# Segment sum: accumulation semaphore primed by one and its waits moved up; the stage-by-stage driver replaced by a list of parts

A Trainium2 kernel in raw Bass, reviewed for correctness before it was run.

## The reference

~~~python
import numpy as np
import jax
import jax.numpy as jnp
def _softmax(x, axis=-1):
    return jax.nn.softmax(x, axis=axis)
def _gelu(x):
    return jax.nn.gelu(x, approximate=True)
def _silu(x):
    return jax.nn.silu(x)
def _sigmoid(x):
    return jax.nn.sigmoid(x)
def _layernorm(x, axis=-1, eps=1e-05):
    m = jnp.mean(x, axis=axis, keepdims=True)
    v = jnp.var(x, axis=axis, keepdims=True)
    return (x - m) / jnp.sqrt(v + eps)
def _scatter_add(tgt, idx, src, axis=0):
    return tgt.at[idx].add(src)
def _segment_sum(src, seg, n):
    return jax.ops.segment_sum(src, seg, n)
kernel_name = 'mk_gnn_ffn_d2_gnn_r32_798d24'
def setup_inputs(seed: int=0):
    np.random.seed(seed)
    _w = jnp.asarray
    def _rec_inputs():
        import jax
        import jax.numpy as jnp
        _gk = jax.random.key(seed)
        x = -0.0002117 + 1 * jax.random.normal(jax.random.fold_in(_gk, 1), (3125, 256), jnp.float32)
        _s = jax.random.randint(jax.random.fold_in(_gk, 2), (25000,), 0, 3125, jnp.int32)
        _d = jax.random.randint(jax.random.fold_in(_gk, 3), (25000,), 0, 3125, jnp.int32)
        _loop = jnp.arange(3125, dtype=jnp.int32)
        src = jnp.concatenate([_s, _d, _loop])
        dst = jnp.concatenate([_d, _s, _loop])
        _o = jnp.argsort(dst, stable=True)
        src = src[_o]
        dst = dst[_o]
        edge_type_20 = jax.random.randint(jax.random.fold_in(_gk, 12), (53125,), 0, 20, jnp.int32)
        edge_weight1 = jax.random.uniform(jax.random.fold_in(_gk, 13), (53125, 1), jnp.float32, 0.0, 0.999998)
        return (x, src, dst, edge_type_20, edge_weight1)
    x, src, dst, edge_type_20, edge_weight1 = _rec_inputs()
    def _L0_gnn_setup():
        import jax, jax.numpy as jnp
        import numpy as np
        N_NODES = 3125
        N_EDGES = 100000
        D_IN = 256
        D_OUT = 256
        key = jax.random.key(seed)
        k1, k2, k3, k4 = jax.random.split(key, 4)
        x = jax.random.normal(k1, (N_NODES, D_IN), dtype=jnp.float32)
        edge_row = jax.random.randint(k2, (N_EDGES,), 0, N_NODES, dtype=jnp.int32)
        edge_col = jax.random.randint(k3, (N_EDGES,), 0, N_NODES, dtype=jnp.int32)
        bound = float(np.sqrt(6.0 / D_IN))
        weight = jax.random.uniform(k4, (D_IN, D_OUT), dtype=jnp.float32, minval=-bound, maxval=bound)
        bias = jnp.zeros((D_OUT,), dtype=jnp.float32)
        return {'x': x, 'edge_row': edge_row, 'edge_col': edge_col, 'weight': weight, 'bias': bias}
    _L0_gnn_all = _L0_gnn_setup()
    _L0_gnn_in = {k: v for k, v in _L0_gnn_all.items() if k in ('weight', 'bias')}
    del _L0_gnn_all
    def _L0_ffn_setup():
        import math
        import jax, jax.numpy as jnp
        import numpy as np
        CAPACITY_FACTOR = 1.25
        TOP_K = 2
        LN_EPS = 1e-05
        def _layer_norm(x, gamma, beta):
            mu = jnp.mean(x, axis=-1, keepdims=True)
            var = jnp.var(x, axis=-1, keepdims=True)
            return (x - mu) * jax.lax.rsqrt(var + LN_EPS) * gamma + beta
        key = jax.random.key(seed)
        ks = jax.random.split(key, 4)
        B, S, D, F, E = (8, 128, 256, 512, 8)
        x = jax.random.normal(ks[0], (B, S, D), dtype=jnp.float32)
        Wr = jax.random.normal(ks[1], (D, E), dtype=jnp.float32) / np.sqrt(D)
        br = jnp.zeros((E,), jnp.float32)
        W1 = jax.random.normal(ks[2], (E, D, F), dtype=jnp.float32) / np.sqrt(D)
        b1 = jnp.zeros((E, F), jnp.float32)
        W2 = jax.random.normal(ks[3], (E, F, D), dtype=jnp.float32) / np.sqrt(F)
        b2 = jnp.zeros((E, D), jnp.float32)
        gamma = jnp.ones((D,), jnp.float32)
        beta = jnp.zeros((D,), jnp.float32)
        return {'x': x, 'Wr': Wr, 'br': br, 'W1': W1, 'b1': b1, 'W2': W2, 'b2': b2, 'gamma': gamma, 'beta': beta}
    _L0_ffn_all = _L0_ffn_setup()
    _L0_ffn_in = {k: v for k, v in _L0_ffn_all.items() if k in ('Wr', 'br', 'W1', 'b1', 'W2', 'b2', 'gamma', 'beta')}
    del _L0_ffn_all
    def _L1_gnn_setup():
        import jax, jax.numpy as jnp
        import numpy as np
        N_NODES = 10000
        N_EDGES = 10000
        NUM_RELS = 20
        IN_FEAT = 256
        OUT_FEAT = 256
        key = jax.random.key(seed)
        k1, k2, k3, k4, k5, k6 = jax.random.split(key, 6)
        h = jax.random.normal(k1, (N_NODES, IN_FEAT), dtype=jnp.float32)
        gain = float(np.sqrt(2.0))
        limit = gain * float(np.sqrt(6.0 / (IN_FEAT + OUT_FEAT)))
        weight = jax.random.uniform(k2, (NUM_RELS, IN_FEAT, OUT_FEAT), dtype=jnp.float32, minval=-limit, maxval=limit)
        norm = jax.random.uniform(k3, (N_EDGES, 1), dtype=jnp.float32)
        edge_src = jax.random.randint(k4, (N_EDGES,), 0, N_NODES, dtype=jnp.int32)
        edge_dst = jax.random.randint(k5, (N_EDGES,), 0, N_NODES, dtype=jnp.int32)
        rel_type = jax.random.randint(k6, (N_EDGES,), 0, NUM_RELS, dtype=jnp.int32)
        return {'h': h, 'weight': weight, 'norm': norm, 'edge_src': edge_src, 'edge_dst': edge_dst, 'rel_type': rel_type}
    _L1_gnn_all = _L1_gnn_setup()
    _L1_gnn_in = {k: v for k, v in _L1_gnn_all.items() if k in ('weight',)}
    del _L1_gnn_all
    def _L1_ffn_setup():
        import jax, jax.numpy as jnp
        import numpy as np
        C = 256
        HID = 1024
        E = 8
        TEMP = 1.0
        key = jax.random.key(seed)
        ks = jax.random.split(key, 7)
        x = jax.random.normal(ks[0], (8, 512, C), dtype=jnp.float32)
        W1 = jax.random.normal(ks[1], (C, HID), dtype=jnp.float32) * 0.02
        b1 = jnp.zeros((HID,), dtype=jnp.float32)
        Wg = jax.random.normal(ks[2], (HID, E), dtype=jnp.float32) * 0.02
        bg = jnp.zeros((E,), dtype=jnp.float32)
        Wd = jax.random.normal(ks[3], (E, HID, C), dtype=jnp.float32) * 0.02
        bd = jnp.zeros((E, C), dtype=jnp.float32)
        return {'x': x, 'W1': W1, 'b1': b1, 'Wg': Wg, 'bg': bg, 'Wd': Wd, 'bd': bd}
    _L1_ffn_all = _L1_ffn_setup()
    _L1_ffn_in = {k: v for k, v in _L1_ffn_all.items() if k in ('W1', 'b1', 'Wg', 'bg', 'Wd', 'bd')}
    del _L1_ffn_all
    return {'x': x, 'src': src, 'dst': dst, 'edge_type_20': edge_type_20, 'edge_weight1': edge_weight1, 'L0_gnn_weight': _L0_gnn_in['weight'], 'L0_gnn_bias': _L0_gnn_in['bias'], 'L0_ffn_Wr': _L0_ffn_in['Wr'], 'L0_ffn_br': _L0_ffn_in['br'], 'L0_ffn_W1': _L0_ffn_in['W1'], 'L0_ffn_b1': _L0_ffn_in['b1'], 'L0_ffn_W2': _L0_ffn_in['W2'], 'L0_ffn_b2': _L0_ffn_in['b2'], 'L0_ffn_gamma': _L0_ffn_in['gamma'], 'L0_ffn_beta': _L0_ffn_in['beta'], 'L1_gnn_weight': _L1_gnn_in['weight'], 'L1_ffn_W1': _L1_ffn_in['W1'], 'L1_ffn_b1': _L1_ffn_in['b1'], 'L1_ffn_Wg': _L1_ffn_in['Wg'], 'L1_ffn_bg': _L1_ffn_in['bg'], 'L1_ffn_Wd': _L1_ffn_in['Wd'], 'L1_ffn_bd': _L1_ffn_in['bd']}
def reference(x, src, dst, edge_type_20, edge_weight1, L0_gnn_weight, L0_gnn_bias, L0_ffn_Wr, L0_ffn_br, L0_ffn_W1, L0_ffn_b1, L0_ffn_W2, L0_ffn_b2, L0_ffn_gamma, L0_ffn_beta, L1_gnn_weight, L1_ffn_W1, L1_ffn_b1, L1_ffn_Wg, L1_ffn_bg, L1_ffn_Wd, L1_ffn_bd):
    import jax
    import jax.numpy as jnp
    def _L0_gnn_ref(x, edge_row, edge_col, weight, bias):
        import jax, jax.numpy as jnp
        import numpy as np
        N_NODES = 3125
        N_EDGES = 100000
        D_IN = 256
        D_OUT = 256
        support = x @ weight
        gathered = jnp.take(support, edge_col, axis=0)
        out = jax.ops.segment_sum(gathered, edge_row, num_segments=N_NODES)
        return out + bias
    def _L0_ffn_ref(x, Wr, br, W1, b1, W2, b2, gamma, beta):
        import math
        import jax, jax.numpy as jnp
        import numpy as np
        CAPACITY_FACTOR = 1.25
        TOP_K = 2
        LN_EPS = 1e-05
        def _layer_norm(x, gamma, beta):
            mu = jnp.mean(x, axis=-1, keepdims=True)
            var = jnp.var(x, axis=-1, keepdims=True)
            return (x - mu) * jax.lax.rsqrt(var + LN_EPS) * gamma + beta
        B, S, D = x.shape
        E = Wr.shape[1]
        N = B * S
        K = TOP_K
        logits = jnp.mean(x, axis=1) @ Wr + br
        routing_weights = jax.nn.softmax(logits, axis=-1)
        capacity = float(math.ceil(N * CAPACITY_FACTOR / E))
        expected_loads = routing_weights.sum(axis=0) * (N / B)
        scale = jnp.where(expected_loads > capacity, capacity / expected_loads, 1.0)
        routing_weights = jax.nn.softmax(routing_weights * scale, axis=-1)
        rw_tok = jnp.broadcast_to(routing_weights[:, None, :], (B, S, E)).reshape(N, E)
        top_w, top_i = jax.lax.top_k(rw_tok, K)
        top_w = jax.nn.softmax(top_w, axis=-1)
        xf = x.reshape(N, D)
        h = jax.nn.gelu(jnp.einsum('nd,edf->enf', xf, W1) + b1[:, None, :], approximate=False)
        y = jnp.einsum('enf,efd->end', h, W2) + b2[:, None, :]
        w_dense = jnp.zeros((N, E), x.dtype).at[jnp.arange(N)[:, None], top_i].add(top_w)
        out = jnp.einsum('ne,end->nd', w_dense, y).reshape(B, S, D)
        out = _layer_norm(out + x, gamma, beta)
        return out
    def _L1_gnn_ref(h, weight, norm, edge_src, edge_dst, rel_type):
        import jax, jax.numpy as jnp
        import numpy as np
        N_NODES = 10000
        N_EDGES = 10000
        NUM_RELS = 20
        IN_FEAT = 256
        OUT_FEAT = 256
        h_all = jnp.einsum('ni,rio->nro', h, weight)
        msg = h_all[edge_src, rel_type] * norm
        agg = jax.ops.segment_sum(msg, edge_dst, num_segments=h.shape[0])
        return jax.nn.relu(agg)
    def _L1_ffn_ref(x, W1, b1, Wg, bg, Wd, bd):
        import jax, jax.numpy as jnp
        import numpy as np
        C = 256
        HID = 1024
        E = 8
        TEMP = 1.0
        orig_shape = x.shape
        xf = x.reshape(-1, orig_shape[-1])
        H = jax.nn.gelu(xf @ W1 + b1, approximate=False)
        probs = jax.nn.softmax((H @ Wg + bg) / TEMP, axis=-1)
        assign = jnp.argmax(probs, axis=-1)
        out = jnp.zeros_like(xf)
        for e in range(Wd.shape[0]):
            y = H @ Wd[e] + bd[e]
            sel = (assign == e)[:, None]
            out = out + jnp.where(sel, probs[:, e:e + 1] * y, 0.0)
        return out.reshape(orig_shape)
    x = x + _L0_gnn_ref(_layernorm(x, axis=-1), src, dst, L0_gnn_weight, L0_gnn_bias)
    x = x + _L0_ffn_ref(_layernorm(x, axis=-1)[None], L0_ffn_Wr, L0_ffn_br, L0_ffn_W1, L0_ffn_b1, L0_ffn_W2, L0_ffn_b2, L0_ffn_gamma, L0_ffn_beta)[0]
    x = x + _L1_gnn_ref(_layernorm(x, axis=-1), L1_gnn_weight, edge_weight1, src, dst, edge_type_20)
    x = x + _L1_ffn_ref(_layernorm(x, axis=-1)[None], L1_ffn_W1, L1_ffn_b1, L1_ffn_Wg, L1_ffn_bg, L1_ffn_Wd, L1_ffn_bd)[0]
    return x
_drawn_inputs = setup_inputs
def setup_inputs(seed=0):
    import zlib
    import numpy as np
    out = dict(_drawn_inputs(seed))
    spreads = {'L0_gnn_bias': (0.0, 0.46),
     'L0_ffn_br': (0.0, 0.1),
     'L0_ffn_b1': (0.0, 0.8),
     'L0_ffn_b2': (0.0, 0.8),
     'L0_ffn_gamma': (1.0, 0.2),
     'L0_ffn_beta': (0.0, 0.53),
     'L1_ffn_b1': (0.0, 0.8),
     'L1_ffn_bg': (0.0, 0.8),
     'L1_ffn_bd': (0.0, 0.8)}
    factors = {'L0_ffn_Wr': 8.0, 'L1_ffn_W1': 8.0, 'L1_ffn_Wg': 8.0, 'L1_ffn_Wd': 8.0}
    for name, (base, spread) in spreads.items():
        noise = np.random.default_rng([zlib.crc32(name.encode()), seed]).standard_normal(out[name].shape)
        drawn = base * np.exp(spread * noise) if base else spread * noise
        out[name] = jnp.asarray(drawn.astype(out[name].dtype))
    for name, factor in factors.items():
        out[name] = (out[name] * factor).astype(out[name].dtype)
    return out
~~~

## The kernel before

This version passed the check below.

Parts that the change does not touch are left out, as marked.

~~~python
from contextlib import ExitStack
import concourse.bass as bass
from concourse import mybir
F32 = mybir.dt.float32
I32 = mybir.dt.int32
ALU = mybir.AluOpType
ACT = mybir.ActivationFunctionType
AX = mybir.AxisListType
P = 128
N = 3125
D = 256
KD = D // P
NT = -(-N // P)
LAST = N - (NT - 1) * P
U = 5
IT = NT // U
NP = NT * P
E = 53125
CH = 4
GE = CH * P
NG = -(-E // GE)
ELAST = E - (NG - 1) * GE
RING = 4
R = 20
RS = 2
SW = R * D // RS
NE = 8
F0, F1 = 512, 1024
K0, K1 = F0 // P, F1 // P
ST = (N - NE) // P + NE
SC = 4
EPS = 1e-5
CAP = float(-(-N * 5 // (4 * NE)))
assert NT == U * IT and NG % RING == 0 and ST % (2 * SC) == 0
def build(nc, x, src, dst, rel, ew, wg, bias, wr, br, w1, b1, w2, b2, gamma, beta,
          wrel, v1, c1, vg, cg, wd, bd, out):
    ctx = ExitStack()
    def sb(name, shape, dt=F32):
        return ctx.enter_context(nc.sbuf_tensor(name, shape, dt))
    def sem(name):
        return ctx.enter_context(nc.semaphore(name))
    def ds(i, n):
        return bass.ds(i, n)
    def scratch(part):
        def run():
            with ExitStack() as own:
                part(lambda name, shape, dt=F32: own.enter_context(nc.sbuf_tensor(name, shape, dt)))
        return run
    support_d = nc.dram_tensor("support_d", (N, D), F32).ap()
    rel_d = nc.dram_tensor("rel_d", (N, R * D), F32).ap()
    rel_rows = rel_d.rearrange("n (r d) -> (n r) d", r=R)
    sorted_d = nc.dram_tensor("sorted_d", (ST * P, D), F32).ap()
    y_d = nc.dram_tensor("y_d", (ST * P, D), F32).ap()
    x_all = sb("x_all", [P, NT, D])
    agg_or_xT = sb("agg_or_xT", [P, NT * D])
    agg = agg_or_xT[:, :].rearrange("p (t d) -> p t d", t=NT)
    xT_all = agg_or_xT[:, :].rearrange("p (k n) -> p k n", k=KD)
    arena = sb("arena", [P, NE * K1 * D])
# ... lines 59 to 94 left out
    b2c = sb("b2c", [P, D])
    src_i = sb("src_i", [P, CH, NG], I32)
    srcrel_i = sb("srcrel_i", [P, CH, NG], I32)
    dst_f = sb("dst_f", [P, CH, NG])
    ew_f = sb("ew_f", [P, CH, NG])
# ... lines 100 to 103 left out
    bank = [ctx.enter_context(nc.psum_tensor(f"bank{i}", [P, 512], F32)) for i in range(8)]
    def tslot(u):
        return bank[u % 3][:, 0:D]
    s_wrel, s_wd, s_v1, s_bd = sem("wrel_loaded"), sem("wd_loaded"), sem("v1_loaded"), sem("bd_loaded")
    s_zero = sem("sorted_d_zeroed")
    class Chain:
# ... lines 110 to 115 left out
    def rsqrt(link, y, v, t):
        link(nc.vector.tensor_scalar(t.bitcast(I32), v.bitcast(I32), 1, None, ALU.logical_shift_right))
        link(nc.vector.tensor_scalar(y.bitcast(I32), t.bitcast(I32), -1.0, float(0x5F3759DF), ALU.mult, ALU.add))
        for _ in range(3):
# ... lines 120 to 122 left out
            link(nc.vector.tensor_tensor(y, y, t, ALU.mult))
    def load_and_constants():
        s_x, s_small, s_const = sem("x_loaded"), sem("small_loaded"), sem("const_step")
        s_ci, s_pad = sem("iota_written"), sem("x_padding_zeroed")
        with nc.Block() as block:
            @block.sync
            def _(sp):
                sp.dma_start(x_all[:, 0:NT - 1, :], x[0:(NT - 1) * P, :].rearrange("(t p) d -> p t d", p=P))\
                    .then_inc(s_x, 16)
                sp.wait_ge(s_pad, 1)
                sp.dma_start(x_all[0:LAST, NT - 1, :], x[(NT - 1) * P:N, :]).then_inc(s_x, 16)
                sp.dma_start(wg_s[:, :, :], wg.rearrange("(k p) n -> p k n", p=P)).then_inc(s_small, 16)
                sp.dma_start(vg_s[:, :, :], vg.rearrange("(k p) n -> p k n", p=P)).then_inc(s_small, 16)
# ... lines 136 to 138 left out
                sp.dma_start(c1_s[:, :], c1.rearrange("(k p) -> p k", p=P),
                             allow_slow_non_contiguous=True).then_inc(s_small, 16)
                for tile, vec in ((bias_s, bias), (gamma_s, gamma), (beta_s, beta), (cg_s, cg)):
                    sp.dma_start(tile[:, :], vec.partition_broadcast(P)).then_inc(s_small, 16)
# ... lines 143 to 157 left out
            def _(dve):
                nc.vector.memset(x_all[:, NT - 1, :], 0.0).then_inc(s_pad, 1)
                dve.wait_ge(s_ci, 2)
                nc.vector.tensor_copy(iota_row[:, :], iota_i[:, :])
                nc.vector.tensor_copy(tile_base[:, :], base_i[:, :])
    @scratch
    def edges(own):
        raw = arena[:, 0:3 * GE].bitcast(I32).rearrange("p (a n) -> p a n", a=3)
        ef = arena[:, 3 * GE:7 * GE].rearrange("p (a n) -> p a n", a=4)
        SRC, SRCREL, DST, EW = range(4)
# ... lines 168 to 171 left out
        s_f, s_t, s_tab, s_ev = sem("edge_rows_ready"), sem("edges_transposed"), sem("spans_summed"), sem("edge_copies")
        with nc.Block() as block:
            @block.sync
            def _(sp):
                sp.wait_ge(s_pad, 3)
# ... lines 177 to 186 left out
            def _(dve):
# ... lines 188 to 205 left out
                dve.wait_ge(s_t, 4)
                nc.vector.tensor_copy(src_i[:, :, :].rearrange("p j g -> p (j g)"), bank[SRC][:, 0:CH * NG])
                nc.vector.tensor_copy(srcrel_i[:, :, :].rearrange("p j g -> p (j g)"), bank[SRCREL][:, 0:CH * NG])
                nc.vector.tensor_copy(dst_f[:, :, :].rearrange("p j g -> p (j g)"), bank[DST][:, 0:CH * NG])
                nc.vector.tensor_copy(ew_f[:, :, :].rearrange("p j g -> p (j g)"), bank[EW][:, 0:CH * NG])
# ... lines 211 to 213 left out
            def _(pe):
# ... lines 215 to 220 left out
                pe.wait_ge(s_f, 2)
                nc.tensor.matmul(bank[4][0:1, 0:NG], tiles[0:NG, 2:3], before[0:NG, 0:NG], start=True, stop=True)
                nc.tensor.matmul(bank[4][0:1, NG:2 * NG], tiles[0:NG, 0:1], ident[0:NG, 0:NG], start=True, stop=True)
                nc.tensor.matmul(bank[4][0:1, 2 * NG:3 * NG], tiles[0:NG, 2:3], ident[0:NG, 0:NG],
                                 start=True, stop=True).then_inc(s_tab, 1)
    def join_stats(link, st, m, v, t):
        link(nc.vector.tensor_tensor(m, st[:, :, 1], st[:, :, 4], ALU.add))
# ... lines 228 to 233 left out
    def row_stats(dve, tag):
        s_bn, s_st = sem(f"{tag}_bn_stats"), sem(f"{tag}_stat_step")
        with dve.Fori(0, IT) as it:
            for u in range(U):
                w = it * U + u
                nc.vector.bn_stats(stat[:, ds(w, 1), :].rearrange("p a s -> p (a s)"),
                                   x_all[:, ds(w, 1), :].rearrange("p a d -> p (a d)")).then_inc(s_bn, 1)
        dve.wait_ge(s_bn, NT)
        link = Chain(dve, s_st)
# ... lines 243 to 247 left out
    def transposes(u):
        for k in range(KD):
            last = nc.tensor.transpose(tslot(u)[:, k * P:(k + 1) * P], xn[:, u, k * P:(k + 1) * P], ident[:, :])
        return last
    def support():
        s_xn, s_T, s_xT, s_mm = sem("p1_xn_ready"), sem("p1_transposed"), sem("p1_xT_ready"), sem("p1_product")
        s_row, s_out = sem("p1_rows_ready"), [sem(f"p1_rows_stored{u}") for u in range(U)]
        rows = hT[:, 0:2, :].rearrange("p a b -> p (a b)").rearrange("p (u d) -> p u d", u=U)
        with nc.Block() as block:
            @block.vector
            def _(dve):
                row_stats(dve, "p1")
                def tile(it, u, first):
                    w = it * U + u
                    if not first:
                        dve.wait_ge(s_T, w - U + 1)
                    normalise(xn[:, u, :], x_all, w).then_inc(s_xn, 1)
                def rows_of(it, u, first):
                    w = it * U + u
# ... lines 267 to 269 left out
                    nc.vector.tensor_copy(rows[:, u, :], bank[3 + u][:, 0:D]).then_inc(s_row, 1)
                    nc.vector.tensor_tensor(x_all[:, ds(w, 1), :], x_all[:, ds(w, 1), :],
                                            bias_s[:, None, :], ALU.add)
                def one_pass(it, first):
                    for u in range(U):
                        tile(it, u, first)
                    for u in range(U):
                        rows_of(it, u, first)
                one_pass(0, True)
                with dve.Fori(1, IT) as it:
                    one_pass(it, False)
            @block.tensor
            def _(pe):
                def one_pass(it, first):
                    for v in range(U + 1):
# ... lines 285 to 290 left out
                        if v > 0:
# ... lines 292 to 299 left out
                            last.then_inc(s_mm, 1)
                one_pass(0, True)
                with pe.Fori(1, IT) as it:
                    one_pass(it, False)
            @block.scalar
            def _(act):
                def one_pass(it, first):
                    for u in range(U):
# ... lines 308 to 311 left out
                        nc.scalar.copy(xT[:, u, :, :].rearrange("p k n -> p (k n)"), tslot(u)).then_inc(s_xT, 1)
                one_pass(0, True)
                with act.Fori(1, IT) as it:
                    one_pass(it, False)
            @block.sync
            def _(sp):
                with sp.Fori(0, IT - 1) as it:
                    for u in range(U):
                        w = it * U + u
                        sp.wait_ge(s_row, w + 1)
                        sp.dma_start(support_d[ds(w * P, P), :], rows[:, u, :]).then_inc(s_out[u], 16)
                for u in range(U):
                    w = (IT - 1) * U + u
                    n = min(P, N - w * P)
                    sp.wait_ge(s_row, w + 1)
                    sp.dma_start(support_d[w * P:w * P + n, :], rows[0:n, u, :]).then_inc(s_out[u], 16)
                for u in range(U):
                    sp.wait_ge(s_out[u], 16 * IT)
    def segment_sum(tag, table, index, weighted, acc):
        s_idx, s_got = sem(f"{tag}_indices_ready"), [sem(f"{tag}_rows_gathered{s}") for s in range(RING)]
        s_used, s_hot, s_sum = sem(f"{tag}_group_used"), sem(f"{tag}_onehot_ready"), sem(f"{tag}_step_summed")
        s_go = sem(f"{tag}_gathers_started")
        s_acc, s_rel, s_ew = sem(f"{tag}_step_added"), sem(f"{tag}_dst_rel_ready"), sem(f"{tag}_weights_ready")
        passes = NG // RING
        with nc.Block() as block:
            @block.scalar
            def _(act):
                def group(it, s, first):
                    g = it * RING + s
                    if not first:
                        act.wait_ge(s_used, g - RING + 1)
                    nc.scalar.copy(idx_slot[:, s, :], index[:, :, ds(g, 1)].rearrange("p j a -> p (j a)"))\
                        .then_inc(s_idx, 1)
                for s in range(RING):
                    group(0, s, True)
                with act.Fori(1, passes) as it:
                    for s in range(RING):
                        group(it, s, False)
            @block.gpsimd
            def _(pool):
                with pool.Fori(0, passes) as it:
                    for s in range(RING):
                        pool.wait_ge(s_idx, it * RING + s + 1)
                        pool.sem_inc(s_go, 1)
                        for j in range(CH):
                            nc.gpsimd.indirect_dma_start(
                                out=ring[:, s, j, :], out_offset=None, in_=table,
                                in_offset=bass.IndirectOffsetOnAxis(ap=idx_slot[:, s, j:j + 1], axis=0),
                            ).then_inc(s_got[s], 16)
            @block.vector
            def _(dve):
                with dve.Fori(0, passes) as it:
                    for s in range(RING):
                        g = it * RING + s
                        step0 = dve.value_load(spans[0:1, 0, ds(g, 1)], min_val=0, max_val=NG * NT)
                        tile0 = dve.value_load(spans[0:1, 1, ds(g, 1)], min_val=0, max_val=NT - 1)
                        count = dve.value_load(spans[0:1, 2, ds(g, 1)], min_val=1, max_val=NT)
                        if weighted:
                            nc.vector.tensor_copy(ew_slot[:, :], ew_f[:, :, ds(g, 1)].rearrange("p j a -> p (j a)"))\
                                .then_inc(s_ew, 1)
                        with dve.Fori(0, count) as i:
                            w = nc.s_assert_within(tile0 + i, 0, NT - 1, skip_runtime_bounds_check_because=
                                                   "a group's tiles end at that of its greatest destination")
                            step = step0 + i
                            nc.vector.tensor_scalar(dst_rel[:, :], dst_f[:, :, ds(g, 1)].rearrange("p j a -> p (j a)"),
                                                    tile_base[:, ds(w, 1)], None, ALU.subtract).then_inc(s_rel, 1)
                            dve.wait_ge(s_rel, step + 1)
                            if weighted:
                                dve.wait_ge(s_ew, g + 1)
                            for j in range(CH):
                                last = nc.vector.tensor_scalar(
                                    onehot[:, j, :], iota_row[:, :], dst_rel[:, j:j + 1],
                                    ew_slot[:, j:j + 1] if weighted else 1.0, ALU.is_equal, ALU.mult)
                            last.then_inc(s_hot, 1)
                            dve.wait_ge(s_sum, step + 1)
                            dve.wait_ge(s_acc, step)
                            nc.vector.tensor_tensor(acc[:, ds(w, 1), :], acc[:, ds(w, 1), :],
                                                    bank[0][:, None, 0:D], ALU.add).then_inc(s_acc, 1)
                        nc.vector.nop().then_inc(s_used, 1)
            @block.tensor
            def _(pe):
                with pe.Fori(0, passes) as it:
                    for s in range(RING):
                        g = it * RING + s
                        step0 = pe.value_load(spans[0:1, 0, ds(g, 1)], min_val=0, max_val=NG * NT)
                        count = pe.value_load(spans[0:1, 2, ds(g, 1)], min_val=1, max_val=NT)
                        with pe.Fori(0, count) as i:
                            step = step0 + i
                            pe.wait_ge(s_got[s], 16 * CH * (it + 1))
                            pe.wait_ge(s_hot, step + 1)
                            pe.wait_ge(s_acc, step)
                            for j in range(CH):
                                last = nc.tensor.matmul(bank[0][:, 0:D], onehot[:, j, :], ring[:, s, j, :],
                                                        start=(j == 0), stop=(j == CH - 1))
                            last.then_inc(s_sum, 1)
    def transposed_norm(tag):
        s_xn, s_T, s_xT = sem(f"{tag}_xn_ready"), sem(f"{tag}_transposed"), sem(f"{tag}_xT_ready")
        with nc.Block() as block:
            @block.vector
            def _(dve):
                row_stats(dve, tag)
                for u in range(U):
                    normalise(xn[:, u, :], x_all, u).then_inc(s_xn, 1)
                with dve.Fori(1, IT) as it:
                    for u in range(U):
                        w = it * U + u
                        dve.wait_ge(s_T, w - U + 1)
                        normalise(xn[:, u, :], x_all, w).then_inc(s_xn, 1)
            @block.tensor
            def _(pe):
                def tile(w, u, first):
                    pe.wait_ge(s_xn, w + 1)
                    if not first or u >= 2:
                        pe.wait_ge(s_xT, w - 1)
                    transposes(u).then_inc(s_T, 1)
                for u in range(U):
                    tile(u, u, True)
                with pe.Fori(1, IT) as it:
                    for u in range(U):
                        tile(it * U + u, u, False)
            @block.scalar
            def _(act):
                with act.Fori(0, IT) as it:
                    for u in range(U):
                        w = it * U + u
                        act.wait_ge(s_T, w + 1)
                        nc.scalar.copy(xT_all[:, :, ds(w * P, P)], tslot(u).rearrange("p (k n) -> p k n", k=KD))\
                            .then_inc(s_xT, 1)
    idx2 = sb("idx2", [1, 2], I32)
    w_pair = sb("w_pair", [P, 2])
    @scratch
    def routing(own):
        col = own("rt_col", [P, KD])
        rt = own("rt_rows", [1, 10, NE])
        sc = own("rt_scalars", [1, 12])
        wd8 = own("rt_wd8", [NE, P])
        s_mean, s_lg, s_step, s_idx = sem("rt_mean"), sem("rt_logits"), sem("rt_step"), sem("rt_experts_known")
        s_exp, s_w, s_e, s_b = sem("rt_exp_asked"), sem("rt_weights"), sem("rt_exp_done"), sem("rt_broadcast")
        s_ld, s_wT, s_b2 = sem("rt_matrices_loaded"), sem("rt_weights_on_partitions"), sem("rt_b2_done")
        with nc.Block() as block:
            @block.vector
            def _(dve):
# ... lines 454 to 512 left out
            def _(pe):
# ... lines 514 to 518 left out
                pe.wait_ge(s_w, 1)
                nc.tensor.matmul(bank[1][:, 0:2], ones[0:1, :], sc[0:1, 10:12], start=True, stop=True)
                nc.tensor.matmul(bank[2][0:NE, 0:1], rt[0:1, 7, :], ones[0:1, 0:1], start=True, stop=True)\
                    .then_inc(s_b, 1)
                pe.wait_ge(s_wT, 1)
                nc.tensor.matmul(bank[3][:, 0:D], wd8[:, :], b2_s[:, :], start=True, stop=True).then_inc(s_b2, 1)
            @block.sync
            def _(sp):
                sp.wait_ge(s_idx, 1)
                for i in range(2):
# ... lines 529 to 533 left out
                    sp.dma_start(b1_s[:, i, :], b1[ds(e, 1), :].rearrange("a (k p) -> p (a k)", p=P),
                                 allow_slow_non_contiguous=True)\
                        .then_inc(s_ld, 16)
                sp.wait_ge(s_ld, 96)
    @scratch
    def top2_ffn(own):
        HW = U * P // 2
# ... lines 541 to 546 left out
        NH = 2 * 2 * K0
        with nc.Block() as block:
            @block.tensor
            def _(pe):
                def chunk(c, first):
# ... lines 552 to 562 left out
                    for u in range(U):
# ... lines 564 to 569 left out
                        last.then_inc(s_y, 1)
                chunk(0, True)
                with pe.Fori(1, IT) as c:
                    chunk(c, False)
            @block.scalar
            def _(act):
                def chunk(c, first):
                    for i in range(NH):
# ... lines 578 to 582 left out
                        nc.scalar.activation(hT[:, f, h * HW:(h + 1) * HW], bank[i % 4][:, 0:HW], ACT.Gelu,
                                             bias=b1_s[:, e, b:b + 1]).then_inc(s_g, 1)
                chunk(0, True)
                with act.Fori(1, IT) as c:
                    chunk(c, False)
            @block.vector
            def _(dve):
                STEPS = 28
                with dve.Fori(0, IT) as c:
                    link = Chain(dve, s_o, c * STEPS)
                    for u in range(U):
                        last = normalise(xn[:, u, :], x_all, c * U + u)
                    link(last)
                    link(nc.vector.tensor_tensor(xn[:, :, :], xn[:, :, :], b2c[:, None, :].to_broadcast([P, U, D]),
# ... lines 597 to 613 left out
                    link(nc.vector.tensor_tensor(o[:, :, :], o[:, :, :], beta_s[:, None, :].to_broadcast([P, U, D]),
                                                 ALU.add))
                    link(nc.vector.tensor_tensor(x_all[:, ds(c * U, U), :], x_all[:, ds(c * U, U), :], o[:, :, :],
                                                 ALU.add))
                    assert link.steps == STEPS
    def relational_table():
# ... lines 620 to 622 left out
        PAIRS = R // 2
        PS = PAIRS // RS
        NB = PS
        with nc.Block() as block:
            @block.gpsimd
            def _(pool):
                nc.gpsimd.memset(agg[:, :, :], 0.0)
            NA, NV = (PS + 1) // 2, PS // 2
            def copies(eng, copy, it, u, done, count, parity):
# ... lines 632 to 640 left out
            def _(dve):
                row_stats(dve, "p3")
                def one_pass(it, first):
                    for u in range(U):
                        if not first:
                            dve.wait_ge(s_T, it * U + u - U + 1)
                        normalise(xn[:, u, :], x_all, it * U + u).then_inc(s_xn, 1)
                    for u in range(U):
                        copies(dve, nc.vector.tensor_copy, it, u, s_cv, NV, 1)
                one_pass(0, True)
                with dve.Fori(1, IT) as it:
                    one_pass(it, False)
            @block.scalar
            def _(act):
                def one_pass(it, first):
                    for u in range(U):
# ... lines 657 to 661 left out
                        copies(act, nc.scalar.copy, it, u, s_ca, NA, 0)
                one_pass(0, True)
                with act.Fori(1, IT) as it:
                    one_pass(it, False)
            @block.tensor
            def _(pe):
                pe.wait_ge(s_wrel, 16 * KD)
                def one_pass(it, first):
                    for u in range(U):
# ... lines 671 to 676 left out
                        for s in range(RS):
                            q = w * RS + s
                            for i in range(PS):
# ... lines 680 to 690 left out
                                last.then_inc(s_mm, 1)
                one_pass(0, True)
                with pe.Fori(1, IT) as it:
                    one_pass(it, False)
            @block.sync
            def _(sp):
                def store(w, s, n):
# ... lines 698 to 709 left out
                for s in range(RS):
                    sp.wait_ge(s_out[s], 16 * NT)
    def add_relu():
        with nc.Block() as block:
            @block.vector
# ... lines 715 to 719 left out
            def _(act):
                for e in range(NE):
                    act.dma_start(wd_s[:, e * K1 * D:(e + 1) * K1 * D].rearrange("p (k d) -> p k d", k=K1),
                                  wd[e, :, :].rearrange("(k p) d -> p k d", p=P)).then_inc(s_wd, 16)
    logit = sb("logit", [P, NT, NE])
    prob = sb("prob", [P, NT])
    pos_i = sb("pos_i", [P, NT], I32)
    expert_i = sb("expert_i", [1, ST], I32)
    HW1 = U * P // 2
    def hidden_products(pe, c, first, s_h, s_g, rhs, width, parts):
        n = K1 * parts
        for i in range(n):
            f, h = divmod(i, parts)
            if not first or i >= 4:
                pe.wait_ge(s_g, c * n + i - 3)
# ... lines 735 to 739 left out
    def choose_logits():
        s_h, s_g, s_l, s_c = sem("p4_hidden_product"), sem("p4_gelu_done"), sem("p4_logits"), sem("p4_logits_copied")
        NH = K1 * 2
        with nc.Block() as block:
            @block.tensor
            def _(pe):
                pe.wait_ge(s_v1, 16)
                def chunk(c, first):
                    hidden_products(pe, c, first, s_h, s_g,
                                    lambda k, h: xT_all[:, k, ds(c * (U * P) + h * HW1, HW1)], HW1, 2)
                    if not first:
                        pe.wait_ge(s_c, c)
# ... lines 752 to 755 left out
                    last.then_inc(s_l, 1)
                chunk(0, True)
                with pe.Fori(1, IT) as c:
                    chunk(c, False)
            @block.scalar
            def _(act):
                def chunk(c, first):
                    for i in range(NH):
# ... lines 764 to 767 left out
                        nc.scalar.activation(hT[:, f, h * HW1:(h + 1) * HW1], bank[i % 4][:, 0:HW1], ACT.Gelu,
                                             bias=c1_s[:, f:f + 1]).then_inc(s_g, 1)
                chunk(0, True)
                with act.Fori(1, IT) as c:
                    chunk(c, False)
            @block.vector
            def _(dve):
# ... lines 775 to 780 left out
    def dispatch(own):
# ... lines 782 to 794 left out
        ALLE = [P, NT, NE]
        with nc.Block() as block:
            @block.vector
            def _(dve):
# ... lines 799 to 820 left out
                link(nc.vector.tensor_copy(run[0][:, :, :], tot[:, :, :]))
                a, step = 0, 1
                while step < NT:
                    link(nc.vector.tensor_copy(run[1 - a][:, 0:step, :], run[a][:, 0:step, :]))
                    link(nc.vector.tensor_tensor(run[1 - a][:, step:NT, :], run[a][:, step:NT, :],
                                                 run[a][:, 0:NT - step, :], ALU.add))
                    a, step = 1 - a, step * 2
                inc = run[a]
                link(nc.vector.tensor_tensor(cnt[:, :, :], inc[:, NT - 1, :, None].to_broadcast([P, NE, NT]),
                                             tile_base[:, None, :].to_broadcast([P, NE, NT]), ALU.is_gt))
                link(nc.vector.tensor_reduce(base[:, :], cnt[:, :, :], AX.X, ALU.add))
                link(nc.vector.tensor_copy(nt[0][:, :], base[:, :]))
                b, step = 0, 1
                while step < NE:
                    link(nc.vector.tensor_copy(nt[1 - b][:, 0:step], nt[b][:, 0:step]))
                    link(nc.vector.tensor_tensor(nt[1 - b][:, step:NE], nt[b][:, step:NE], nt[b][:, 0:NE - step],
                                                 ALU.add))
                    b, step = 1 - b, step * 2
                upto = nt[b]
                link(nc.vector.tensor_tensor(base[:, :], upto[:, :], base[:, :], ALU.subtract))
# ... lines 841 to 852 left out
                for w in range(NT):
                    u = w % U
                    if w >= U:
                        dve.wait_ge(s_put[u], 16 * (w // U))
                    nc.vector.tensor_scalar(xn[:, u, :], x_all[:, w, :], mean[:, w:w + 1], rstd[:, w:w + 1],
                                            ALU.subtract, ALU.mult).then_inc(s_xn, 1)
            @block.scalar
# ... lines 860 to 863 left out
            def _(pe):
                pe.wait_ge(s_sel, 1)
                rows = sel[:, :, :].rearrange("p t e -> p (t e)")
                nc.tensor.matmul(bank[0][:, 0:NT * NE], before[:, :], rows, start=True, stop=True)
                nc.tensor.matmul(bank[1][:, 0:NT * NE], ones[:, :], rows, start=True, stop=True).then_inc(s_cum, 1)
            @block.gpsimd
            def _(pool):
# ... lines 871 to 880 left out
    def sorted_experts():
        CD = SC * D
# ... lines 883 to 885 left out
        W = SC * P
        CN = ST // SC
# ... lines 888 to 891 left out
        rows_out = y_d.rearrange("(c u p) d -> c p u d", p=P, u=SC)
        with nc.Block() as block:
            @block.sync
            def _(sp):
                for i in range(2):
# ... lines 897 to 904 left out
            def _(pe):
                pe.wait_ge(s_v1, 16)
                pe.wait_ge(s_wd, 16 * NE)
                def chunk(c, i, first):
                    pe.wait_ge(s_in[i], 16 * (c // 2 + 1) if isinstance(c, int) else 16 * (c - i) // 2 + 16)
# ... lines 910 to 916 left out
                    pe.wait_ge(s_xT, (c + 1) * SC)
                    hidden_products(pe, c, first, s_h, s_g, lambda k, h: xsT[:, k, :], W, 1)
                    for u in range(SC):
                        e = pe.value_load(expert_i[0:1, ds(c * SC + u, 1)], min_val=0, max_val=NE - 1)
# ... lines 921 to 927 left out
                        last.then_inc(s_y, 1)
                chunk(0, 0, True)
                chunk(1, 1, False)
                with pe.Fori(1, CN // 2) as it:
                    for i in range(2):
                        chunk(it * 2 + i, i, False)
            @block.scalar
            def _(act):
                def chunk(c, first):
                    for f in range(K1):
# ... lines 938 to 940 left out
                        nc.scalar.activation(hT[:, f, 0:W], bank[f % 4][:, 0:W], ACT.Gelu,
                                             bias=c1_s[:, f:f + 1]).then_inc(s_g, 1)
                chunk(0, True)
                with act.Fori(1, CN) as c:
                    chunk(c, False)
            @block.vector
            def _(dve):
                dve.wait_ge(s_bd, 16)
                def chunk(c, first):
                    for u in range(SC):
# ... lines 951 to 957 left out
                    for u in range(SC):
# ... lines 959 to 963 left out
                        nc.vector.tensor_tensor(yo[:, u, :], bd_s[:, ds(e, 1), :].rearrange("p a d -> p (a d)"), y,
                                                ALU.add).then_inc(s_r, 1)
                chunk(0, True)
                with dve.Fori(1, CN) as c:
                    chunk(c, False)
            @block.gpsimd
            def _(pool):
# ... lines 971 to 974 left out
                pool.wait_ge(s_st, 16 * CN)
    def combine():
        s_got, s_add, s_out = [sem(f"cb_gathered{u}") for u in range(U)], sem("cb_added"), sem("cb_stored")
        with nc.Block() as block:
            @block.gpsimd
            def _(pool):
# ... lines 981 to 984 left out
                    nc.gpsimd.indirect_dma_start(
                        out=xn[0:n, w % U, :], out_offset=None, in_=y_d,
                        in_offset=bass.IndirectOffsetOnAxis(ap=pos_i[0:n, w:w + 1], axis=0)).then_inc(s_got[w % U], 16)
            @block.vector
            def _(dve):
                for w in range(NT):
                    n = P if w < NT - 1 else LAST
                    dve.wait_ge(s_got[w % U], 16 * (w // U + 1))
                    nc.vector.scalar_tensor_tensor(
                        out=x_all[0:n, w, :], in0=xn[0:n, w % U, :], scalar=prob[0:n, w:w + 1],
                        in1=x_all[0:n, w, :], op0=ALU.mult, op1=ALU.add).then_inc(s_add, 1)
            @block.sync
            def _(sp):
                for c in range(IT):
                    sp.wait_ge(s_add, (c + 1) * U)
                    if c < IT - 1:
                        sp.dma_start(out[c * U * P:(c + 1) * U * P, :].rearrange("(t p) d -> p t d", p=P),
                                     x_all[:, c * U:(c + 1) * U, :]).then_inc(s_out, 16)
                sp.dma_start(out[c * U * P:(NT - 1) * P, :].rearrange("(t p) d -> p t d", p=P),
                             x_all[:, c * U:NT - 1, :]).then_inc(s_out, 16)
                sp.dma_start(out[(NT - 1) * P:N, :], x_all[0:LAST, NT - 1, :]).then_inc(s_out, 16)
                sp.wait_ge(s_out, 16 * (IT + 1))
    valid = sb("valid", [P, 1])
    ZERO_DMAS = 4
    def prefetch():
        zeros = hT[:, 0:4, :].rearrange("p a b -> p (a b)")[:, 0:ST * D // ZERO_DMAS]
        s_z = sem("zeros_ready")
        with nc.Block() as block:
            @block.vector
            def _(dve):
                nc.vector.memset(zeros, 0.0).then_inc(s_z, 1)
                nc.vector.tensor_scalar(valid[:, :], before[:, LAST:LAST + 1], 1.0, None, ALU.mult)
            @block.scalar
            def _(act):
                act.wait_ge(s_z, 1)
                rows = sorted_d.rearrange("(p r) d -> p (r d)", p=P)
                n = ST * D // ZERO_DMAS
                for i in range(ZERO_DMAS):
                    act.dma_start(rows[:, i * n:(i + 1) * n], zeros).then_inc(s_zero, 16)
                for k in range(KD):
                    act.dma_start(wrel_s[:, k, :, :], wrel[:, k * P:(k + 1) * P, :].rearrange("r p d -> p r d"))\
                        .then_inc(s_wrel, 16)
                act.dma_start(v1_s[:, :, :], v1.rearrange("(k p) n -> p k n", p=P)).then_inc(s_v1, 16)
                act.dma_start(bd_s[:, :, :], bd.partition_broadcast(P)).then_inc(s_bd, 16)
                act.wait_ge(s_zero, 16 * ZERO_DMAS)
    with ctx:
        load_and_constants()
        if STOP > 0:
            edges()
        if STOP > 1:
            prefetch()
            support()
        if STOP > 2:
            segment_sum("sum1", support_d, src_i, False, x_all)
        if STOP > 3:
            transposed_norm("ln2")
        if STOP > 4:
            routing()
            top2_ffn()
        if STOP > 5:
            relational_table()
        if STOP > 6:
            segment_sum("sum3", rel_rows, srcrel_i, True, agg)
            add_relu()
        if STOP > 7:
            transposed_norm("ln4")
            choose_logits()
            dispatch()
        if STOP > 8:
            sorted_experts()
            combine()
        if STOP < 9:
            with nc.Block() as block:
                @block.sync
                def _(sp):
                    sp.wait_ge(s_wrel, 32)
                    sp.wait_ge(s_v1, 16)
                    sp.wait_ge(s_bd, 16)
                    if STOP > 6: sp.wait_ge(s_wd, 128)
STOP = 9
INS = ["x", "src", "dst", "edge_type_20", "edge_weight1", "L0_gnn_weight", "L0_gnn_bias", "L0_ffn_Wr", "L0_ffn_br",
       "L0_ffn_W1", "L0_ffn_b1", "L0_ffn_W2", "L0_ffn_b2", "L0_ffn_gamma", "L0_ffn_beta", "L1_gnn_weight",
       "L1_ffn_W1", "L1_ffn_b1", "L1_ffn_Wg", "L1_ffn_bg", "L1_ffn_Wd", "L1_ffn_bd"]
def kernel(**inputs):
    import numpy as np
    import concourse.bacc as bacc
    from concourse.bass_utils import run_bass_kernel_spmd
    nc = bacc.Bacc("TRN2", target_bir_lowering=False, num_devices=1)
    arrays, args = {}, []
    for name in INS:
        a = np.ascontiguousarray(inputs[name])
        arrays[f"in_{name}"] = a
        args.append(nc.dram_tensor(f"in_{name}", a.shape, mybir.dt.from_np(a.dtype), kind="ExternalInput").ap())
    out = nc.dram_tensor("out", (N, D), F32, kind="ExternalOutput").ap()
    build(nc, *args, out)
    r = run_bass_kernel_spmd(nc, [arrays], core_ids=[0])
    return r.results[0]["out"]
~~~

## The change

The vector engine raises `s_acc` by one before its loop in `segment_sum`, so that every wait on that semaphore asks for at least one instead of starting at zero. The tensor engine and the vector engine both wait for `step + 1`, which means the same as before: all earlier additions have completed. The staged `STOP` switch used during bring-up is removed, and the sixteen parts of the kernel run in order from a list.

~~~diff
--- before.py
+++ after.py
@@ -359,8 +359,9 @@
                                 in_offset=bass.IndirectOffsetOnAxis(ap=idx_slot[:, s, j:j + 1], axis=0),
                             ).then_inc(s_got[s], 16)
             @block.vector
             def _(dve):
+                dve.sem_inc(s_acc, 1)
                 with dve.Fori(0, passes) as it:
                     for s in range(RING):
                         g = it * RING + s
                         step0 = dve.value_load(spans[0:1, 0, ds(g, 1)], min_val=0, max_val=NG * NT)
@@ -383,9 +384,9 @@
                                     onehot[:, j, :], iota_row[:, :], dst_rel[:, j:j + 1],
                                     ew_slot[:, j:j + 1] if weighted else 1.0, ALU.is_equal, ALU.mult)
                             last.then_inc(s_hot, 1)
                             dve.wait_ge(s_sum, step + 1)
-                            dve.wait_ge(s_acc, step)
+                            dve.wait_ge(s_acc, step + 1)
                             nc.vector.tensor_tensor(acc[:, ds(w, 1), :], acc[:, ds(w, 1), :],
                                                     bank[0][:, None, 0:D], ALU.add).then_inc(s_acc, 1)
                         nc.vector.nop().then_inc(s_used, 1)
             @block.tensor
@@ -398,9 +399,9 @@
                         with pe.Fori(0, count) as i:
                             step = step0 + i
                             pe.wait_ge(s_got[s], 16 * CH * (it + 1))
                             pe.wait_ge(s_hot, step + 1)
-                            pe.wait_ge(s_acc, step)
+                            pe.wait_ge(s_acc, step + 1)
                             for j in range(CH):
                                 last = nc.tensor.matmul(bank[0][:, 0:D], onehot[:, j, :], ring[:, s, j, :],
                                                         start=(j == 0), stop=(j == CH - 1))
                             last.then_inc(s_sum, 1)
@@ -1026,43 +1027,20 @@
                         .then_inc(s_wrel, 16)
                 act.dma_start(v1_s[:, :, :], v1.rearrange("(k p) n -> p k n", p=P)).then_inc(s_v1, 16)
                 act.dma_start(bd_s[:, :, :], bd.partition_broadcast(P)).then_inc(s_bd, 16)
                 act.wait_ge(s_zero, 16 * ZERO_DMAS)
+    parts = [
+        load_and_constants, edges, prefetch, support,
+        lambda: segment_sum("sum1", support_d, src_i, False, x_all),
+        lambda: transposed_norm("ln2"), routing, top2_ffn,
+        relational_table,
+        lambda: segment_sum("sum3", rel_rows, srcrel_i, True, agg),
+        add_relu,
+        lambda: transposed_norm("ln4"), choose_logits, dispatch, sorted_experts, combine,
+    ]
     with ctx:
-        load_and_constants()
-        if STOP > 0:
-            edges()
-        if STOP > 1:
-            prefetch()
-            support()
-        if STOP > 2:
-            segment_sum("sum1", support_d, src_i, False, x_all)
-        if STOP > 3:
-            transposed_norm("ln2")
-        if STOP > 4:
-            routing()
-            top2_ffn()
-        if STOP > 5:
-            relational_table()
-        if STOP > 6:
-            segment_sum("sum3", rel_rows, srcrel_i, True, agg)
-            add_relu()
-        if STOP > 7:
-            transposed_norm("ln4")
-            choose_logits()
-            dispatch()
-        if STOP > 8:
-            sorted_experts()
-            combine()
-        if STOP < 9:
-            with nc.Block() as block:
-                @block.sync
-                def _(sp):
-                    sp.wait_ge(s_wrel, 32)
-                    sp.wait_ge(s_v1, 16)
-                    sp.wait_ge(s_bd, 16)
-                    if STOP > 6: sp.wait_ge(s_wd, 128)
-STOP = 9
+        for part in parts:
+            part()
 INS = ["x", "src", "dst", "edge_type_20", "edge_weight1", "L0_gnn_weight", "L0_gnn_bias", "L0_ffn_Wr", "L0_ffn_br",
        "L0_ffn_W1", "L0_ffn_b1", "L0_ffn_W2", "L0_ffn_b2", "L0_ffn_gamma", "L0_ffn_beta", "L1_gnn_weight",
        "L1_ffn_W1", "L1_ffn_b1", "L1_ffn_Wg", "L1_ffn_bg", "L1_ffn_Wd", "L1_ffn_bd"]
 def kernel(**inputs):
~~~

## The check

The check is the build for the chip, then a run in the instruction-level simulator with its race detector on. The run must end, and the outputs must be finite and agree with the reference within bounds. The ways it can end:

A. it passes
B. a data race: two accesses to the same memory (SBUF, PSUM or DRAM) that nothing orders, a PSUM bank conflict among them
C. a semaphore race: a wait that different increments can meet, or an increment or clear that is not ordered with a wait and can change what the wait sees
D. deadlock or hang: instructions wait on each other for ever, whether the build finds the cycle, the simulator stops, or the run times out
E. NaN or inf turns up in an output or on the way
F. wrong values: finite, but they differ from the reference by more than the check allows
G. a read of memory that was never written or still holds another tile's data, or an access out of bounds
H. the build refuses the kernel: no space, an operand or instruction that the hardware rules do not allow, or a check of the builder such as low-precision accumulation
I. the chip stops the program with an error

## The review, before the run

**`s_acc`, count by count.** The semaphore has two sources, both on the vector engine: `dve.sem_inc(s_acc, 1)` once before the loop, and the `.then_inc(s_acc, 1)` on the accumulating `tensor_tensor`, once per step. After k additions it holds k + 1. Both waits moved by the same amount, to `dve.wait_ge(s_acc, step + 1)` and `pe.wait_ge(s_acc, step + 1)`. At step 0 each needs 1, which the priming increment supplies. At step k each needs k + 1, which is the primer plus additions 0 to k-1. No addition is skipped and none is demanded early.

**Deadlock.** At step 0 the tensor engine waits for `s_got`, `s_hot >= 1` and `s_acc >= 1`. The vector engine issues the primer before any wait of its own in this block, so it cannot be blocked behind the tensor engine. It then raises `s_hot` and waits for `s_sum`, which the matmuls raise. No cycle appears. The step after the last leaves no wait outstanding.

**Can another increment meet a wait?** Addition k is issued only after `dve.wait_ge(s_sum, step + 1)`. That needs the matmul of step k, which follows the tensor engine's own wait for k + 1. When that wait passes, the value is therefore exactly k + 1. The primer precedes addition 0 in the vector program, and addition 0 also lies behind the vector engine's `s_acc >= 1`. The two kinds of increment cannot swap.

**`bank[0]`.** Matmuls write it, and the addition reads it after `s_sum`. The next step's `start=(j == 0)` matmul waits for the addition's completion through `s_acc`. The order is that of the version that passed.

**`acc`.** Two successive additions may touch the same tile when groups share a boundary tile. The second waits for the first's completion increment, not merely for program order.

**`onehot`, `dst_rel`, `ew_slot`.** They are rewritten in step k + 1 after `s_sum >= k + 1`, so the matmuls have finished reading `onehot`. The waits on `s_rel` and `s_ew` are unchanged.

**Group reuse.** `nc.vector.nop().then_inc(s_used, 1)` still comes after the last step's `s_sum` wait, so `ring` and `idx_slot` are released as before. `s_got[s]` still counts 64 per pass.

**Two calls.** `sum1` and `sum3` each create their own `f"{tag}_step_added"` semaphore, so the extra 1 left by the first call does not reach the second. Starting values are fresh, just as for `s_idx`, which is also raised at once in its block.

**Operand ranges.** NG is 104, `passes` is 26 and RING is 4. With sorted destinations, consecutive groups share at most a boundary tile, so the steps number roughly 104 to 128. `step + 1` is already used in the waits on `s_rel`, `s_hot` and `s_sum`, so the register expression is not new. `sem_inc` is already used as `pool.sem_inc(s_go, 1)`.

**The list of parts.** With `STOP = 9` the old driver ran load, edges, prefetch, support, sum1, ln2, routing, top2, relational table, sum3, add_relu, ln4, logits, dispatch, sorted experts, combine. The list has the same sixteen in the same order. Parts under `@scratch` return `run()` without arguments, so `part()` suits them. `dispatch(own)` was also called bare before.

**Names.** The loop name `part` does not disturb `scratch(part)`, whose parameter is local. `parts` in `hidden_products` is a parameter too. The removed `if STOP < 9` block never ran. A use of `STOP` in unseen lines would be a NameError, but none is visible.

**Memory and numerics.** No buffer, shape, dtype or arithmetic instruction changed.

**Least trusted place.** `dve.sem_inc(s_acc, 1)` mixes a sequencer increment with engine completion increments on one semaphore. The Trainium skill's PSUM page warns that a sequencer instruction's increment does not signal completion of earlier engine work. Here it need not: it stands for no work, and every real completion stays attached to the `tensor_tensor`.

Chances: A 93%, B 1%, C 2%, D 1%, E 0.3%, F 0.7%, G 0.5%, H 1%, I 0.5%.

Forecast: A

## The result

The version passed the check.

## Which parts matter

Each of these was run through the same check:

- the change without its part at lines 387 to 387 (from `dve.wait_ge(s_acc, step)`) of the kernel before: passed the check
- the change without its part at lines 402 to 402 (from `pe.wait_ge(s_acc, step)`) of the kernel before: passed the check
- the change without its part at lines 1030 to 1064 (from `with ctx:`) of the kernel before: passed the check

## Why

The change passes because it shifts a count without changing which additions each wait covers. Before it, `s_acc` held k after k additions and step k waited for k. Now `dve.sem_inc(s_acc, 1)` runs once before the loop, so the value after k additions is k + 1, and both waits ask for `step + 1`. Each still asks for additions 0 to k-1.

**Step 0.** The tensor engine stops at `pe.wait_ge(s_acc, step + 1)`, which needs 1 before any addition exists. The primer supplies it. It stands first in the vector program of that block, ahead of every wait there, so nothing the tensor engine does can hold it back.

**Which increment meets a wait.** Addition k is issued only after `dve.wait_ge(s_sum, step + 1)`. That needs the matmuls of step k, which come after the tensor engine's own wait for k + 1. Primer and additions therefore arrive in one fixed order. `sum1` and `sum3` make separate semaphores from their tags, so the primer of one call cannot count in the other.

**`bank[0]`.** The matmul with `start=(j == 0)` of step k overwrites what addition k-1 reads. `pe.wait_ge(s_acc, step + 1)` orders the two, on an increment attached to the `tensor_tensor` itself.

The run that puts `pe.wait_ge(s_acc, step)` back under the primer also passed. There the wait covers only additions up to k-2. The order that remains goes through `pe.wait_ge(s_hot, step + 1)`: the one-hots of step k follow addition k-1 in the vector program, so their increment comes after it there. As far as this run shows, the wait on `s_acc` is a second guard on the bank.

**`acc`.** Neighbouring groups can add to the same tile. `dve.wait_ge(s_acc, step + 1)` orders those additions. The run that puts `dve.wait_ge(s_acc, step)` back also passed. Addition k still needs `s_sum` of step k, whose matmuls needed `s_acc` at k + 1, which means addition k-1 was complete.

Each of the two waits can thus be weakened by one, and the check still passes, while the other stays at `step + 1`. Weakening both under the primer was not run.

**The driver.** The list holds the same sixteen parts in the order the old code took with `STOP = 9`. The run that restores the old driver passed too, so the two are alike to the check.

**Slips to look for (not run).** By the code the first two hang; what the check would say of the third is open.

- Without the primer, and with both waits at `step + 1`, step 0 cannot finish. The tensor engine waits at `pe.wait_ge(s_acc, step + 1)`, ahead of its matmuls. The first increment of `s_acc` would come from the addition, which stands after `dve.wait_ge(s_sum, step + 1)` and so needs those matmuls.
- A vector wait of `step + 2` would stop at step 0, asking for the very addition that stands after it.
- A primer inside the loop over `passes` would add one per pass, so the waits would fall one addition further behind with each pass. The order through `s_hot` would remain.

**Not settled.** No run left out the primer alone, so its necessity rests on the code. The runs do not show how the race detector orders one vector instruction after another; that `s_hot` alone was enough in the weakened run is the reading of the code that fits the pass.

## On a chip

Nothing shown ran on a chip. By the Trainium skill's PSUM page, a sequencer increment does not show that earlier engine work is complete and a PSUM bank collision is an error, but this version does not lean on the primer for that: the code keeps the increments that guard `bank[0]` and `acc` on the `tensor_tensor`. The weakened tensor-engine wait, which leans on vector program order, is less certain to carry over, and nothing shown settles it.

## The review in hindsight

The forecast was right, and the count decided it: "At step k each needs k + 1, which is the primer plus additions 0 to k-1." Together with the observation that the primer is issued before any wait of the vector engine in the block, this closed deadlock and early release. The check of the sixteen parts in order also agrees with the run that restored the old driver.

What the review left out is how much slack these waits have. It says that the next matmul "waits for the addition's completion through `s_acc`" and that the second addition "waits for the first's completion increment", as though each wait alone held its order. The runs show that the check still passes when either is one weaker while the other stays. The code shows why: the one-hots of step k follow addition k-1 in the vector program, and `s_sum` of step k already implies the tensor engine's wait. This did not affect the forecast. It would have shown that a single wait that asks for one too few need not appear as a failure here.

## What to carry to other kernels

When a semaphore is primed with an offset, write down its value after k events and check that every wait moved by the same amount, and that the primer stands before anything its first waiter could block. Make sure the real completions stay on the engine instructions, or that a wait or an explicit drain for them stands before the sequencer increment, since a sequencer increment alone does not show that earlier engine work is complete. A pass does not prove that each wait is exact: here two waits could each be one too weak, with the other kept, and still pass, because another path gave an order that the check accepted.
